# A change to a kernel

A Trainium2 kernel in raw Bass. Each change is traced through the code before it is run; then its result is given, and at the end why.

## The inputs

From the reference program:

~~~python
kernel_name = 'mk_macaron_d2_jaxref_r4_6c9dce'
~~~

The reference program's inputs, by name, type and shape:

~~~text
L0_attn_x: float32 [2, 2048, 256]
L0_attn_W_in: float32 [256, 512]
L0_attn_conv_w: float32 [256, 1, 3]
L0_attn_W_B: float32 [256, 16]
L0_attn_W_C: float32 [256, 16]
L0_attn_W_delta: float32 [256, 256]
L0_attn_delta_base: float32 [256]
L0_attn_W_tau: float32 [256, 256]
L0_attn_A_log: float32 [256, 16]
L0_attn_W_out: float32 [256, 256]
L0_ffn_w_gate: float32 [704, 256]
L0_ffn_w_up: float32 [704, 256]
L0_ffn_w_down: float32 [256, 704]
L1_attn_W_qkv: float32 [256, 3072]
L1_attn_W_o1: float32 [1024, 256]
L1_attn_W_o2: float32 [256, 256]
L1_attn_gamma: float32 [256]
L1_ffn_Wg: float32 [256, 16]
L1_ffn_bg: float32 [16]
L1_ffn_W1: float32 [16, 256, 1024]
L1_ffn_b1: float32 [16, 1024]
L1_ffn_W2: float32 [16, 1024, 256]
L1_ffn_b2: float32 [16, 256]
~~~

## The kernel

This version passes the check below. Parts that the changes do not touch are left out, as marked.

~~~python
from contextlib import ExitStack
import numpy as np
import concourse.bass as bass
from concourse import mybir
F32 = mybir.dt.float32
BF16 = mybir.dt.bfloat16
F16 = mybir.dt.float16
I32 = mybir.dt.int32
U32 = mybir.dt.uint32
ALU = mybir.AluOpType
ACT = mybir.ActivationFunctionType
AX = mybir.AxisListType
P = 128
D = 256
KD = D // P
BATCH, SEQ = 2, 2048
TOK = BATCH * SEQ
NT = TOK // P
GRP = 512
NG = TOK // GRP
# ... lines 21 to 27 left out
        self.eng, self.sem, self.base, self.n = eng, sem, 0, 0
    def start(self, base):
        self.base, self.n = base, 0
# ... lines 31 to 49 left out
    for sem in sems:
# ... lines 51 to 55 left out
def wait_apart(eng, sem, value, met):
    value = eng.to_reg(value)
    eng.wait_ge(*met)
    eng.wait_ge(sem, value)
def rows(t, size=D):
    return bass.ds(t * size, size)
# ... lines 62 to 74 left out
def norm_stats(nc, ctx, name):
    sb = lambda n, s: ctx.enter_context(nc.sbuf_tensor(f"{name}_{n}", s, F32))
    sem = lambda n: nc.alloc_semaphore(name=f"{name}_{n}")
# ... lines 78 to 82 left out
def norm_vector(nc, dve, X, n, tiles=(0, NT)):
# ... lines 84 to 87 left out
    with dve.Fori(first // 4, end // 4) as k:
        for u in range(4):
            t = k * 4 + u
            dve.bn_stats(n["stats"][:, bass.ds(t * 6, 6)], X[:, rows(t)]).then_inc(n["stats_done"], 1)
# ... lines 92 to 131 left out
def ffn_weights(nc, ident, wg_dram, wu_dram, wd_dram, parked):
    sizes = [min(P, FFN - r * P) for r in range(FT)]
    with ExitStack() as ctx:
        sb = lambda n, s: ctx.enter_context(nc.sbuf_tensor(n, s, F32))
        sem = lambda n: nc.alloc_semaphore(name=n)
# ... lines 137 to 143 left out
        turned = [ctx.enter_context(nc.psum_tensor(f"w_turned{i}", [P, 1024], F32)) for i in range(2)]
        loaded, quant, turn, copied, chain, stored, cleared = map(
# ... lines 146 to 170 left out
        def _(dve):
            c = Chain(dve, chain)
# ... lines 173 to 182 left out
        def _(pe):
            for j, (n, kind, r, size, width, at) in enumerate(jobs):
# ... lines 185 to 187 left out
                for c in range(-(-width // P)):
                    cols = min(P, width - c * P)
                    first = (n % 2) * FULL + at + c * P
                    last = pe.transpose(turned[j % 2][0:cols, c * P:c * P + size], wq[0:size, first:first + cols],
# ... lines 192 to 194 left out
        def _(act):
            act.wait_ge(cleared, 1)
            for j, (n, kind, r, size, width, at) in enumerate(jobs):
                act.wait_ge(turn, j + 1)
                for c in range(-(-width // P)):
                    cols = min(P, width - c * P)
                    if kind == "gu":
                        w, rt = divmod(r, FT)
                        dst = wguT[0:cols, c * 2 * FFN + w * FFN + rt * P:c * 2 * FFN + w * FFN + rt * P + size]
                    else:
                        dst = wdT[0:cols, c * D + r * P:c * D + (r + 1) * P]
                    last = act.copy(dst, turned[j % 2][0:cols, c * P:c * P + size])
# ... lines 207 to 216 left out
def ffn(nc, X, ident, parked, name):
    HALF = FFN // 2
    BOTH = FFN + D
    NB, NH = BOTH // QB, FFN // QB
    with ExitStack() as ctx:
        sb = lambda n, s: ctx.enter_context(nc.sbuf_tensor(f"{name}_{n}", s, F32))
        ps = lambda n: ctx.enter_context(nc.psum_tensor(f"{name}_{n}", [P, 512], F32))
        sem = lambda n: nc.alloc_semaphore(name=f"{name}_{n}")
# ... lines 225 to 235 left out
        xn_ready, rounded, xq_ready, hq_ready, x_turned, xT_ready, gate_ready, up_ready, silu_ready, h_taken, \
            h_turned, hT_ready, out_ready, added, chain = map(sem, (
                "xn_ready", "rounded", "xq_ready", "hq_ready", "x_turned", "xT_ready", "gate_ready", "up_ready",
                "silu_ready", "h_taken", "h_turned", "hT_ready", "out_ready", "added", "chain"))
# ... lines 240 to 247 left out
        def _(dve):
            norm_vector(nc, dve, X, norm)
            c = Chain(dve, chain)
            def slot(t, b, has_x, has_h):
                if has_x:
                    dve.tensor_scalar(src[:, FFN:], X[:, rows(t + 2)], norm["mean"][:, bass.ds(t + 2, 1)],
                                      norm["rstd"][:, bass.ds(t + 2, 1)], ALU.subtract, ALU.mult)\
                        .then_inc(xn_ready, 1)
                if has_h:
                    dve.wait_ge(up_ready, t + 1)
                    dve.wait_ge(silu_ready, t + 1)
                    for i in range(2):
                        cols = slice(i * HALF, (i + 1) * HALF)
                        dve.tensor_tensor(src[:, cols], silu[:, cols], up_ps[i][:, 0:HALF], ALU.mult)\
# ... lines 262 to 278 left out
            def add_back(t):
                dve.wait_ge(out_ready, t + 1)
                dve.scalar_tensor_tensor(out=X[:, rows(t)], in0=out_ps[:, 0:D], scalar=0.5,
                                         in1=X[:, rows(t)], op0=ALU.mult, op1=ALU.add).then_inc(added, 1)
# ... lines 283 to 285 left out
            dve.wait_ge(added, NT)
# ... lines 287 to 300 left out
        def _(pe):
            def slot(t, b, has_x, has_h):
# ... lines 303 to 323 left out
                if has_h:
                    wait_unless_first(pe, added, t)
# ... lines 326 to 330 left out
                    last.then_inc(out_ready, 1)
# ... lines 332 to 341 left out
        def _(act):
            norm_scalar(nc, act, norm)
            def slot(t, b, has_x, has_h):
                if has_x:
                    act.wait_ge(x_turned, t + 3)
                    wait_unless_first(act, up_ready, t + 1)
                    act.copy(xqT[:, b * D:(b + 1) * D], xT_ps[:, 0:D]).then_inc(xT_ready, 1)
# ... lines 349 to 352 left out
                if has_h:
                    act.wait_ge(h_turned, t + 1)
                    wait_unless_first(act, out_ready, t)
                    act.copy(hqT[:, 0:3 * P], hT_ps[0][:, 0:3 * P]).then_inc(hT_ready, 1)
                    rest = FFN - 5 * P
                    act.copy(hqT[:, 3 * P:5 * P], hT_ps[1][:, 0:2 * P])
                    act.copy(hqT[0:rest, 5 * P:6 * P], hT_ps[1][0:rest, 2 * P:3 * P]).then_inc(hT_ready, 1)
# ... lines 360 to 378 left out
S_N = 16
CHUNKS = SEQ // GRP
EPS_BAR = 1e-6
def mamba(nc, X, ident, dram, name="mix"):
    with ExitStack() as outer:
        keep = lambda n, s, dt=F32: outer.enter_context(nc.sbuf_tensor(f"{name}_{n}", s, dt))
        val = keep("val", [P, KD * TOK])
        gate = keep("gate", [P, KD * TOK])
        u = keep("u", [P, KD * TOK])
# ... lines 388 to 391 left out
        with ExitStack() as ctx:
            BC = ctx.enter_context(nc.sbuf_tensor(name + "_BC", [2 * S_N, TOK], F32))
            mamba_delta(nc, dram, val, u, BC, A, w_out, name + "_dt")
            mamba_scan(nc, X, ident, val, gate, u, BC, A, w_out, mean, rstd, name + "_scan")
def mamba_project(nc, X, ident, dram, val, gate, mean, rstd, name):
    with ExitStack() as ctx:
        sb = lambda n, s: ctx.enter_context(nc.sbuf_tensor(f"{name}_{n}", s, F32))
        ps = lambda n: ctx.enter_context(nc.psum_tensor(f"{name}_{n}", [P, 512], F32))
        sem = lambda n: nc.alloc_semaphore(name=f"{name}_{n}")
# ... lines 401 to 406 left out
        w_loaded, xn_ready, x_turned, xT_ready, z_ready, z_taken, kept = map(
# ... lines 408 to 414 left out
        def _(dve):
# ... lines 416 to 418 left out
            def normed(g, b):
                if not (isinstance(g, int) and g < 2):
                    dve.wait_ge(x_turned, g - 1)
                for j in range(GT):
                    t = g * GT + j
                    last = dve.tensor_scalar(xn[:, (b * GT + j) * D:(b * GT + j + 1) * D], X[:, rows(t)],
                                             norm["mean"][:, bass.ds(t, 1)], norm["rstd"][:, bass.ds(t, 1)],
# ... lines 426 to 455 left out
        def _(act):
            norm_scalar(nc, act, norm)
            def first(g, b):
# ... lines 459 to 461 left out
                for c in range(KD):
                    last = act.copy(xT[:, (b * KD + c) * GRP:(b * KD + c + 1) * GRP], xT_ps[c][:, :])
                last.then_inc(xT_ready, 1)
            def second(g, b):
                act.wait_ge(z_ready, g + 1)
                for m in range(KD):
                    act.copy(val[:, bass.ds(g * GRP + m * TOK, GRP)], z_ps[m][:, :])
                for m in range(KD):
                    last = act.activation(gate[:, bass.ds(g * GRP + m * TOK, GRP)], z_ps[KD + m][:, :], ACT.Silu)
# ... lines 471 to 473 left out
def mamba_delta(nc, dram, val, u, BC, A, w_out, name):
    with ExitStack() as ctx:
        sb = lambda n, s: ctx.enter_context(nc.sbuf_tensor(f"{name}_{n}", s, F32))
        ps = lambda n: ctx.enter_context(nc.psum_tensor(f"{name}_{n}", [P, 512], F32))
        sem = lambda n: nc.alloc_semaphore(name=f"{name}_{n}")
# ... lines 479 to 490 left out
        w_loaded, conv_chain, conv_done, u_ready, proj_ready, comb_ready, tau_ready, e_ready, one_ready, \
            ln_ready, dt_chain, delta_ready, a_ready, a_exp, dt_mag, series_step, series_ready, du_ready = map(sem, (
# ... lines 493 to 510 left out
        def _(dve):
# ... lines 512 to 514 left out
            for i, (m, b) in enumerate(PIECES):
                o = m * TOK + b * SEQ
# ... lines 517 to 528 left out
            with dve.Fori(0, NG // 2) as k:
                for b in range(2):
# ... lines 531 to 547 left out
                    for m in range(KD):
                        cols = slice(m * GRP, (m + 1) * GRP)
                        dve.scalar_tensor_tensor(out=val[:, bass.ds(g * GRP + m * TOK, GRP)],
                                                 in0=half(tau, b)[:, cols], scalar=0.0, in1=lb[:, cols],
                                                 op0=ALU.max, op1=ALU.add).then_inc(delta_ready, 1)
            dve.wait_ge(delta_ready, (NG + 2) * KD)
        @block.gpsimd
        def _(pool):
            pool.wait_ge(w_loaded, LOADS * 16)
            with pool.Fori(0, NG // 2) as k:
                for b in range(2):
                    g = k * 2 + b
                    wait_apart(pool, e_ready, PRIMED + g + 1, (w_loaded, LOADS * 16))
                    pool.tensor_scalar(half(mag, b), half(e, b), -0.5, 1.0, ALU.mult, ALU.add).then_inc(series_step, 1)
                    pool.wait_ge(series_step, g + 1)
                    pool.tensor_tensor(half(mag, b), half(mag, b), half(e, b), ALU.mult).then_inc(series_ready, 1)
                    for m in range(KD):
                        at = bass.ds(g * GRP + m * TOK, GRP)
                        wait_apart(pool, delta_ready, (g + 2) * KD + m + 1, (w_loaded, LOADS * 16))
                        pool.tensor_tensor(u[:, at], u[:, at], val[:, at], ALU.mult).then_inc(du_ready, 1)
            pool.wait_ge(du_ready, NG * KD)
        @block.tensor
        def _(pe):
            pe.wait_ge(w_loaded, LOADS * 16)
            with pe.Fori(0, NG) as g:
                pe.wait_ge(u_ready, len(PIECES))
                pe.wait_ge(comb_ready, PRIMED + g)
                x = [u[:, bass.ds(g * GRP + c * TOK, GRP)] for c in range(KD)]
                for c in range(KD):
                    pe.matmul(bc_ps[0:2 * S_N, :], w_bc[:, c * 2 * S_N:(c + 1) * 2 * S_N], x[c],
                              start=(c == 0), stop=(c == KD - 1))
                for m in range(KD):
                    for c in range(KD):
                        last = pe.matmul(comb_ps[m][:, :], w_delta[:, c * D + m * P:c * D + (m + 1) * P], x[c],
                                         start=(c == 0), stop=(c == KD - 1))
                last.then_inc(proj_ready, 1)
                pe.wait_ge(comb_ready, PRIMED + g + 1)
                pe.wait_ge(e_ready, PRIMED + g)
                for m in range(KD):
                    for c in range(KD):
                        last = pe.matmul(tau_ps[m][:, :], w_tau[:, c * D + m * P:c * D + (m + 1) * P],
                                         comb[:, c * GRP:(c + 1) * GRP], start=(c == 0), stop=(c == KD - 1))
                last.then_inc(tau_ready, 1)
        @block.scalar
        def _(act):
            prime(act, comb_ready, e_ready)
            act.wait_ge(w_loaded, LOADS * 16)
            act.activation(A[:, :], a_log[:, :], ACT.Exp).then_inc(a_exp, 1)
            for i, (m, b) in enumerate(PIECES):
                act.wait_ge(conv_done, i + 1)
                piece = u[:, m * TOK + b * SEQ:m * TOK + (b + 1) * SEQ]
                act.activation(piece, piece, ACT.Silu).then_inc(u_ready, 1)
            with act.Fori(0, NG // 2) as k:
                for b in range(2):
                    g = k * 2 + b
                    act.wait_ge(proj_ready, g + 1)
                    act.copy(BC[:, bass.ds(g * GRP, GRP)], bc_ps[0:2 * S_N, :])
                    for m in range(KD):
                        last = act.activation(comb[:, m * GRP:(m + 1) * GRP], comb_ps[m][:, :], ACT.Identity,
                                              bias=base[:, m:m + 1])
                    last.then_inc(comb_ready, 1)
                    act.wait_ge(tau_ready, g + 1)
                    act.wait_ge(delta_ready, (g + 1) * KD)
                    for m in range(KD):
                        cols = slice(m * GRP, (m + 1) * GRP)
                        act.copy(half(tau, b)[:, cols], tau_ps[m][:, :])
                        last = act.activation(half(mag, b)[:, cols], tau_ps[m][:, :], ACT.Abs)
                    last.then_inc(dt_mag, 1)
                    act.wait_ge(dt_mag, g + 1)
                    act.activation(half(e, b), half(mag, b), ACT.Exp, scale=-1.0).then_inc(e_ready, 1)
                    act.wait_ge(one_ready, g + 1)
                    act.activation(half(ln, b), half(one_e, b), ACT.Ln).then_inc(ln_ready, 1)
def mamba_scan(nc, X, ident, delta, gate, du, BC, A, w_out, mean, rstd, name):
    W = KD * GRP
    AHEAD = 2
    with ExitStack() as ctx:
        sb = lambda n, s: ctx.enter_context(nc.sbuf_tensor(f"{name}_{n}", s, F32))
        ps = lambda n: ctx.enter_context(nc.psum_tensor(f"{name}_{n}", [P, 512], F32))
        sem = lambda n: nc.alloc_semaphore(name=f"{name}_{n}")
        state, carry = sb("state", [P, KD * S_N]), sb("carry", [P, NG])
# ... lines 628 to 633 stand in the diff
        xn = sb("xn", [P, D])
# ... lines 635 to 644 stand in the diff
        def turns(eng, body):
            with eng.Fori(0, NG - 1) as g:
                body(g, False)
            body(NG - 1, True)
        @block.gpsimd
        def _(pool):
            prime(pool, *[input_ready] * AHEAD)
            c = Chain(pool, pool_chain)
# ... lines 653 to 659 stand in the diff
                    c.n += 1
                    c.link(pool.tensor_tensor(cols(tanh, b, 1), cols(tanh, b, 1), cols(den, b, 0), ALU.mult))
                    pool.wait_ge(inverse_ready, unit + 1)
                    both = lambda ap: ap.rearrange("p (m t) -> p m t", m=KD)
                    one = inv[:, b * GRP:(b + 1) * GRP].unsqueeze(1).to_broadcast([P, KD, GRP])
                    c.link(pool.tensor_tensor(both(cols(tanh, b)), both(cols(tanh, b)), one, ALU.mult))
                    pool.wait_ge(factors, unit + 1)
                    pool.tensor_tensor(cols(dub, b), cols(dub, b), cols(tanh, b), ALU.mult).then_inc(input_ready, 1)
            turns(pool, body)
        @block.scalar
        def _(act):
            act.wait_ge(set_up, 1)
            def body(g, last):
                x = [delta[:, bass.ds(g * GRP + m * TOK, GRP)] for m in range(KD)]
                for n in range(S_N):
                    b, unit = n % 2, g * S_N + n
                    a = lambda m, t: t[:, m * S_N + n:m * S_N + n + 1]
                    wait_apart(act, input_ready, unit + AHEAD - 1, (set_up, 1))
                    for m in range(KD):
                        act.activation(cols(den, b, m), x[m], ACT.Identity, scale=a(m, A), bias=eps[:, 0:1])
                    for m in range(KD):
                        act.activation(cols(tanh, b, m), x[m], ACT.Tanh, scale=a(m, half_A))
                    wait_apart(act, scanned, (unit + AHEAD - 1) * KD, (set_up, 1))
# ... lines 683 to 688 stand in the diff
            prime(dve, *[scanned] * (AHEAD * KD), *[hc_ready] * AHEAD, yg_ready, added)
            dve.memset(eps[:, :], EPS_BAR)
            dve.memset(state[:, :], 0.0)
            c = Chain(dve, chain)
            c.link(dve.memset(carry[:, :], 1.0))
            c.link(dve.memset(carry[:, :].rearrange("p (b c) -> p b c", b=BATCH)[:, :, 0:1], 0.0))
            dve.tensor_scalar(half_A[:, :], A[:, :], 0.5, None, ALU.mult).then_inc(set_up, 1)
            dve.wait_ge(set_up, 1)
            def make_input(g, n):
                b, unit = n % 2, g * S_N + n
                dve.wait_ge(bars_ready, unit + 1)
                one = inv[:, b * GRP:(b + 1) * GRP]
                dve.wait_ge(input_ready, unit + AHEAD - 1)
                dve.tensor_tensor(one, cols(den, b, 0), cols(den, b, 1), ALU.mult).then_inc(pair_ready, 1)
                dve.scalar_tensor_tensor(out=cols(tanh, b), in0=cols(a_bar, b), scalar=1.0,
# ... lines 704 to 715 stand in the diff
                dve.wait_ge(hc_ready, unit + AHEAD)
                for m in range(KD):
                    at = m * S_N + n
                    dve.tensor_tensor_scan(cols(hs, 0, m), cols(a_bar, b, m), cols(dub, b, m),
                                           state[:, at:at + 1], ALU.mult, ALU.add).then_inc(scanned, 1)
                dve.wait_ge(c_ready, unit + 1)
                if n >= 2:
                    dve.wait_ge(summed, unit - 1)
                dve.wait_ge(scanned, (unit + AHEAD + 1) * KD)
                for m in range(KD):
                    at = m * S_N + n
                    dve.tensor_copy(state[:, at:at + 1], hs[:, (m + 1) * GRP - 1:(m + 1) * GRP])
                    done = dve.tensor_tensor(cols(hc, b, m), cols(hs, 0, m), c_ps[b][:, :], ALU.mult)
                done.then_inc(hc_ready, 1)
            def add_out(g):
                dve.wait_ge(out_ready, g + 1)
                for j in range(GT):
                    t = g * GT + j
                    dve.wait_ge(added, PRIMED + t)
                    dve.tensor_scalar(xn[:, :], X[:, rows(t)], mean[:, bass.ds(t, 1)],
                                      rstd[:, bass.ds(t, 1)], ALU.subtract, ALU.mult).then_inc(xn_chain, 1)
                    dve.wait_ge(xn_chain, t * 2 + 1)
                    dve.tensor_tensor(xn[:, :], xn[:, :], X[:, rows(t)], ALU.add).then_inc(xn_chain, 1)
                    dve.wait_ge(xn_chain, t * 2 + 2)
                    dve.tensor_tensor(X[:, rows(t)], xn[:, :], out_ps[j // 2][:, (j % 2) * D:(j % 2 + 1) * D],
                                      ALU.add).then_inc(added, 1)
            def body(g, last, out_of_before):
                c.start(2 + g)
                dve.wait_ge(hc_ready, g * S_N + AHEAD)
                c.link(dve.tensor_scalar(state[:, :], state[:, :], carry[:, bass.ds(g, 1)], None, ALU.mult))
                for n in range(S_N):
                    if n + 1 < S_N:
                        make_input(g, n + 1)
                    elif not last:
                        make_input(g + 1, 0)
                    recur(g, n)
                    if n == 1 and out_of_before:
                        add_out(g - 1)
                dve.wait_ge(summed, (g + 1) * S_N)
                for m in range(KD):
                    done = dve.tensor_tensor(cols(yg, 0, m), y_ps[m][:, :],
                                             gate[:, bass.ds(g * GRP + m * TOK, GRP)], ALU.mult)
                done.then_inc(yg_ready, 1)
            make_input(0, 0)
            body(0, False, False)
            with dve.Fori(1, NG - 1) as g:
                body(g, False, True)
            body(NG - 1, True, True)
            add_out(NG - 1)
            dve.wait_ge(added, PRIMED + NT)
        @block.tensor
        def _(pe):
            select = lambda n: ident[0:2 * S_N, n:n + 1].to_broadcast([2 * S_N, P])
            def spread_b(g, n):
                pe.matmul(b_ps[n % 2][:, :], select(n), BC[:, bass.ds(g * GRP, GRP)], start=True, stop=True)\
                    .then_inc(b_ready, 1)
            def spread_c(g, n):
                pe.matmul(c_ps[n % 2][:, :], select(S_N + n), BC[:, bass.ds(g * GRP, GRP)], start=True, stop=True)\
                    .then_inc(c_ready, 1)
            def body(g, last):
                pe.wait_ge(yg_ready, PRIMED + g)
                for n in range(S_N):
                    unit = g * S_N + n
                    ahead = (g, n + AHEAD) if n + AHEAD < S_N else None if last else (g + 1, n + AHEAD - S_N)
                    if ahead:
                        wait_apart(pe, factors, unit + 1, (set_up, 1))
                        spread_b(*ahead)
                    pe.wait_ge(hc_ready, unit + AHEAD + 1)
                    for m in range(KD):
                        done = pe.matmul(y_ps[m][:, :], ident[:, :], cols(hc, n % 2, m),
                                         start=(n == 0), stop=(n == S_N - 1))
                    done.then_inc(summed, 1)
                    if ahead:
                        wait_apart(pe, hc_ready, unit + AHEAD + 1, (set_up, 1))
                        spread_c(*ahead)
                pe.wait_ge(yg_ready, PRIMED + g + 1)
                pe.wait_ge(added, PRIMED + g * GT)
                for j in range(GT):
                    for c in range(KD):
                        done = pe.matmul(out_ps[j // 2][:, (j % 2) * D:(j % 2 + 1) * D],
                                         yg[:, c * GRP + j * P:c * GRP + (j + 1) * P],
                                         w_out[:, c * D:(c + 1) * D], start=(c == 0), stop=(c == KD - 1))
                done.then_inc(out_ready, 1)
            for n in range(AHEAD):
                spread_b(0, n)
                spread_c(0, n)
            turns(pe, body)
EXPERTS, HID = 16, 1024
CAP = TOK // EXPERTS
CT = CAP // P
HT = HID // P
OUTSIDE = 1 << 20
def moe(nc, X, ident, dram, name):
    slots_in = nc.dram_tensor(f"{name}_slots_in", (TOK, D), F32, kind="Internal").ap()
    slots_out = nc.dram_tensor(f"{name}_slots_out", (TOK, D), F32, kind="Internal").ap()
    with ExitStack() as outer:
        keep = lambda n, s, dt=F32: outer.enter_context(nc.sbuf_tensor(f"{name}_{n}", s, dt))
        ksem = lambda n: nc.alloc_semaphore(name=f"{name}_{n}")
        wide = keep("wide", [P, NT * D])
        weight = keep("weight", [P, NT])
        put, get = keep("put", [P, NT], U32), keep("get", [P, NT], U32)
        w1, w2 = keep("w1", [P, 2 * KD * HID]), keep("w2", [P, 2 * HT * D])
        b1, b2 = keep("b1", [P, 2 * HT]), keep("b2", [P, 2 * D])
        w_loaded = [ksem("w_loaded0"), ksem("w_loaded1")]
        def load_expert(sp, e, b):
            sp.dma_start(w1[:, b * KD * HID:(b + 1) * KD * HID].rearrange("p (c n) -> p c n", c=KD),
                         dram["W1"][bass.ds(e, 1)].rearrange("e (c p) n -> p (e c) n", p=P)).then_inc(w_loaded[b], 16)
            sp.dma_start(w2[:, b * HT * D:(b + 1) * HT * D].rearrange("p (c n) -> p c n", c=HT),
                         dram["W2"][bass.ds(e, 1)].rearrange("e (c p) n -> p (e c) n", p=P)).then_inc(w_loaded[b], 16)
            sp.dma_start(b1[:, b * HT:(b + 1) * HT], dram["b1"][bass.ds(e, 1)].rearrange("e (c p) -> p (e c)", p=P),
                         allow_slow_non_contiguous=True).then_inc(w_loaded[b], 16)
            sp.dma_start(b2[:, b * D:(b + 1) * D], dram["b2"][bass.ds(e, 1)].to_broadcast([P, D]))\
                .then_inc(w_loaded[b], 16)
        moe_route(nc, X, ident, dram, wide, weight, put, get, slots_in, load_expert, name + "_route")
        moe_experts(nc, ident, w1, w2, b1, b2, w_loaded, load_expert, slots_in, slots_out, name + "_exp")
        moe_combine(nc, X, wide, weight, get, slots_out, name + "_comb")
def moe_route(nc, X, ident, dram, wide, weight, put, get, slots_in, load_expert, name):
    NE = NT * EXPERTS
    with ExitStack() as ctx:
        sb = lambda n, s, dt=F32: ctx.enter_context(nc.sbuf_tensor(f"{name}_{n}", s, dt))
        ps = lambda n: ctx.enter_context(nc.psum_tensor(f"{name}_{n}", [P, 512], F32))
        sem = lambda n: nc.alloc_semaphore(name=f"{name}_{n}")
        norm = norm_stats(nc, ctx, name)
        wg, bg = sb("wg", [P, KD * EXPERTS]), sb("bg", [P, EXPERTS])
        zero = sb("zero", [P, D])
        xs, xT = sb("xs", [P, 2 * D]), sb("xT", [P, 2 * D])
        logits, exps = sb("logits", [P, NE]), sb("exps", [P, NE])
        best, total = sb("best", [P, NT]), sb("total", [P, NT])
        is_best, expert_of = sb("is_best", [P, NE]), sb("expert_of", [P, NT])
        number = sb("number", [P, NE])
        onehot, onehot16 = sb("onehot", [P, NE]), sb("onehot16", [P, NE], BF16)
        before, ones = sb("before", [P, P], BF16), sb("ones", [P, P], BF16)
        carry, tile_sum, run = sb("carry", [P, NE]), sb("tile_sum", [P, NE]), sb("run", [P, NE])
        place = sb("place", [P, NT])
        kept, lost = sb("kept", [P, NT]), sb("lost", [P, NT])
        xT_ps = [ps("xT0"), ps("xT1")]
        logit_ps = [ps("logit0"), ps("logit1")]
        place_ps, sum_ps = ps("place_ps"), ps("sum_ps")
        w_loaded, zero_set, zeroed, made, xn_ready, xs_ready, x_turned, xT_ready, logit_ready, logit_taken, \
            chain, shifted, exp_ready, hot_ready, placed, put_ready, sent = map(sem, (
                "w_loaded", "zero_set", "zeroed", "made", "xn_ready", "xs_ready", "x_turned", "xT_ready",
                "logit_ready", "logit_taken", "chain", "shifted", "exp_ready", "hot_ready", "placed",
                "put_ready", "sent"))
        te = lambda ap: ap.rearrange("p (t e) -> p t e", e=EXPERTS)
        block = ctx.enter_context(nc.Block())
        @block.sync
        def _(sp):
            sp.dma_start(wg[:, :].rearrange("p (c e) -> p c e", c=KD),
# ... lines 864 to 873 left out
        def _(pool):
# ... lines 875 to 883 left out
            for t in range(NT):
                pool.indirect_dma_start(slots_in, bass.IndirectOffsetOnAxis(ap=put[:, t:t + 1], axis=0),
                                        wide[:, t * D:(t + 1) * D], None,
                                        bounds_check=TOK - 1, oob_is_err=False).then_inc(sent, 16)
            pool.wait_ge(sent, NT * 16)
        @block.vector
        def _(dve):
            prime(dve, logit_taken)
            norm_vector(nc, dve, X, norm)
            with dve.Fori(0, NT // 4) as k:
                for u in range(4):
                    t = k * 4 + u
                    dve.tensor_scalar(wide[:, rows(t)], X[:, rows(t)], norm["mean"][:, bass.ds(t, 1)],
                                      norm["rstd"][:, bass.ds(t, 1)], ALU.subtract, ALU.mult).then_inc(xn_ready, 1)
            dve.wait_ge(w_loaded, 2 * 16)
            with dve.Fori(0, NT // 2) as k:
                for b in range(2):
                    t = k * 2 + b
                    dve.wait_ge(logit_ready, PRIMED + t + 1)
                    dve.tensor_tensor(logits[:, bass.ds(t * EXPERTS, EXPERTS)], logit_ps[b][:, 0:EXPERTS],
                                      bg[:, :], ALU.add).then_inc(logit_taken, 1)
            dve.wait_ge(logit_taken, PRIMED + NT)
            c = Chain(dve, chain)
# ... lines 907 to 934 left out
            c.link(dve.tensor_scalar(get[:, :], place[:, :], float(TOK - 1), None, ALU.min))
# ... lines 936 to 963 left out
        def _(act):
            norm_scalar(nc, act, norm)
            def first(t, b):
# ... lines 967 to 969 left out
                act.copy(xs[:, b * D:(b + 1) * D], wide[:, rows(t)]).then_inc(xs_ready, 1)
            def second(t, b):
# ... lines 972 to 974 left out
                act.copy(xT[:, b * D:(b + 1) * D], xT_ps[b][:, 0:D]).then_inc(xT_ready, 1)
# ... lines 976 to 978 left out
def moe_experts(nc, ident, w1, w2, b1, b2, w_loaded, load_expert, slots_in, slots_out, name):
    with ExitStack() as ctx:
        sb = lambda n, s: ctx.enter_context(nc.sbuf_tensor(f"{name}_{n}", s, F32))
        ps = lambda n: ctx.enter_context(nc.psum_tensor(f"{name}_{n}", [P, 512], F32))
        sem = lambda n: nc.alloc_semaphore(name=f"{name}_{n}")
# ... lines 984 to 991 left out
        x_turned, xT_ready, h_ready, relu_ready, y_ready, y_taken = map(sem, (
            "x_turned", "xT_ready", "h_ready", "relu_ready", "y_ready", "y_taken"))
        block = ctx.enter_context(nc.Block())
        def load_x(sp, e, b):
            sp.dma_start(x[:, b * CT * D:(b + 1) * CT * D].rearrange("p (s d) -> p s d", d=D),
                         slots_in[bass.ds(e * CAP, CAP), :].rearrange("(s p) d -> p s d", p=P))\
# ... lines 998 to 1010 left out
        def _(pool):
            with pool.Fori(0, EXPERTS // 2) as k:
                for b in range(2):
                    e = k * 2 + b
                    pool.wait_ge(y_taken, PRIMED + e + 1)
                    pool.dma_start(slots_out[bass.ds(e * CAP, CAP), :].rearrange("(s p) d -> p s d", p=P),
# ... lines 1017 to 1065 left out
        def _(act):
            prime(act, xT_ready)
            def take_x(e):
                act.wait_ge(x_turned, e + 1)
                act.wait_ge(h_ready, PRIMED + e * HT)
                act.copy(xT[:, :], xT_ps[:, :]).then_inc(xT_ready, 1)
# ... lines 1072 to 1101 left out
def moe_combine(nc, X, wide, weight, get, slots_out, name):
    PARTS = 4
    with ExitStack() as ctx:
        fetched = [nc.alloc_semaphore(name=f"{name}_fetched{i}") for i in range(PARTS)]
        added = nc.alloc_semaphore(name=f"{name}_added")
        block = ctx.enter_context(nc.Block())
        @block.gpsimd
        def _(pool):
            for t in range(NT):
                pool.indirect_dma_start(wide[:, t * D:(t + 1) * D], None, slots_out,
                                        bass.IndirectOffsetOnAxis(ap=get[:, t:t + 1], axis=0))\
                    .then_inc(fetched[t * PARTS // NT], 16)
        @block.vector
        def _(dve):
            for i in range(PARTS):
                dve.wait_ge(fetched[i], NT // PARTS * 16)
                with dve.Fori(i * NT // PARTS, (i + 1) * NT // PARTS) as t:
                    dve.scalar_tensor_tensor(out=X[:, rows(t)], in0=wide[:, rows(t)], scalar=weight[:, bass.ds(t, 1)],
                                             in1=X[:, rows(t)], op0=ALU.mult, op1=ALU.add).then_inc(added, 1)
            dve.wait_ge(added, NT)
HEADS, HEAD = 16, 64
PAIR = 2 * HEAD
# ... lines 1124 to 1139 left out
def attention(nc, X, ident, dram, rope, name="att"):
    with ExitStack() as outer:
        keep = lambda n, s, dt=F32: outer.enter_context(nc.sbuf_tensor(f"{name}_{n}", s, dt))
        unit, per_unit, soft = keep("unit", [P, 3]), keep("per_unit", [P, 3]), keep("soft", [P, 1])
        attention_units(nc, ident, dram, unit, per_unit, soft, name + "_units")
        for b in range(BATCH):
            with ExitStack() as ctx:
                acc = ctx.enter_context(nc.sbuf_tensor(f"{name}_acc{b}", [P, QT * D], F32))
                with ExitStack() as inner:
# ... lines 1149 to 1151 left out
                    attention_heads(nc, ident, dram, rope, xh, xl, unit, per_unit, soft, acc, f"{name}_b{b}")
                attention_out(nc, X, ident, dram, acc, b, f"{name}_out{b}")
def attention_units(nc, ident, dram, unit, per_unit, soft, name):
    with ExitStack() as ctx:
        sb = lambda n, s: ctx.enter_context(nc.sbuf_tensor(f"{name}_{n}", s, F32))
        ps = lambda n: ctx.enter_context(nc.psum_tensor(f"{name}_{n}", [P, 512], F32))
        sem = lambda n: nc.alloc_semaphore(name=f"{name}_{n}")
# ... lines 1159 to 1163 left out
        peaks_ready, turned, diagonal_ready, spread, chain = map(
            sem, ("peaks_ready", "turned", "diagonal_ready", "spread", "chain"))
# ... lines 1166 to 1172 left out
        def _(dve):
            k = Chain(dve, chain)
# ... lines 1175 to 1189 left out
            k.link(dve.tensor_copy(unit[:, :], spread_ps[:, 0:3]))
            k.link(dve.reciprocal(per_unit[:, :], unit[:, :]))
            k.link(dve.tensor_tensor(soft[:, :], unit[:, 0:1], unit[:, 1:2], ALU.mult))
# ... lines 1193 to 1199 left out
def attention_norm(nc, X, ident, xh, xl, batch, name):
    T0 = batch * QT
    with ExitStack() as ctx:
        sb = lambda n, s: ctx.enter_context(nc.sbuf_tensor(f"{name}_{n}", s, F32))
        ps = lambda n: ctx.enter_context(nc.psum_tensor(f"{name}_{n}", [P, 512], F32))
        sem = lambda n: nc.alloc_semaphore(name=f"{name}_{n}")
# ... lines 1206 to 1208 left out
        xn_ready, x_turned, xh_ready, xl_ready = map(sem, ("xn_ready", "x_turned", "xh_ready", "xl_ready"))
# ... lines 1210 to 1242 left out
        def _(act):
            norm_scalar(nc, act, norm, (T0, T0 + QT))
            for t in range(QT):
                act.wait_ge(x_turned, t + 1)
                for c in range(KD):
                    last = act.copy(xh[:, c * SEQ + t * P:c * SEQ + (t + 1) * P], xT_ps[t % 2][:, c * P:(c + 1) * P])
# ... lines 1249 to 1267 left out
    earlier = [SIDE[u] for u in sorted(SIDE) if u < v and exists(SIDE[u])]
# ... lines 1269 to 1280 left out
def attention_heads(nc, ident, dram, rope, xh, xl, unit, per_unit, soft, acc, name):
    with ExitStack() as ctx:
        sb = lambda n, s, dt=F32: ctx.enter_context(nc.sbuf_tensor(f"{name}_{n}", s, dt))
        ps = lambda n, w=512: ctx.enter_context(nc.psum_tensor(f"{name}_{n}", [P, w], F32))
        sem = lambda n: nc.alloc_semaphore(name=f"{name}_{n}")
# ... lines 1286 to 1312 left out
        masks, w_step, w_split, qk_projected, raw_ready, rope_step, roped, v_projected, v_high, v_ready, scored, \
            found, maxed, expd, p_turned, high_ready, low_ready, p_done, part_taken, chain, lows, shares, shared, \
            joined, \
            join_step, normed, h_turned, hT_ready, o_ready, added = map(sem, (
                "masks", "w_step", "w_split", "qk_projected", "raw_ready", "rope_step", "roped", "v_projected",
                "v_high", "v_ready", "scored", "found", "maxed", "expd", "p_turned", "high_ready", "low_ready",
                "p_done", "part_taken", "chain", "lows", "shares", "shared", "joined", "join_step", "normed", "h_turned",
                "hT_ready", "o_ready", "added"))
# ... lines 1321 to 1352 left out
        def _(sp):
            def turn(t, b, _, kind):
# ... lines 1355 to 1357 left out
                for w in range(3):
                    sp.dma_start(w_pair[:, w * KD * PAIR:(w + 1) * KD * PAIR].rearrange("p (c n) -> p c n", c=KD),
                                 dram["W_qkv"][:, bass.ds((t + 1) * PAIR + w * INNER, PAIR)]
# ... lines 1361 to 1370 left out
                sp.dma_start(wo[:, (1 - b) * D:(2 - b) * D], dram["W_o1"][bass.ds((t + 1) * PAIR, PAIR), :])\
# ... lines 1372 to 1456 left out
        def _(pe):
# ... lines 1458 to 1470 left out
            def side(t, b, loads, job, before, bank):
# ... lines 1472 to 1479 left out
                elif what == "out":
                    pe.wait_ge(added, out_count(t, i + 1))
                elif what == "v of the turn before":
                    wait_unless_first(pe, v_ready, v_count(t, 0))
                elif what == "out of the turn before":
                    pe.wait_ge(added, out_count(t, 0))
                what, i = job
                if what == "qk":
# ... lines 1488 to 1490 left out
                    for c in range(KD):
                        tokens = slice(c * SEQ + i % CH * GRP, c * SEQ + (i % CH + 1) * GRP)
                        cols = slice((w * KD + c) * PAIR, (w * KD + c + 1) * PAIR)
                        pe.matmul(side_ps[:, :], wh[:, cols], xh[:, tokens], start=(c == 0), stop=False)
                        pe.matmul(side_ps[:, :], wh[:, cols], xl[:, tokens], start=False, stop=False)
                        last = pe.matmul(side_ps[:, :], wl[:, cols], xh[:, tokens], start=False, stop=(c == KD - 1))
                    last.then_inc(qk_projected, 1)
                elif what == "v":
                    for j in range(GT):
                        out = side_ps[:, j * P:(j + 1) * P]
                        for c in range(KD):
                            tokens = slice(c * SEQ + (i * GT + j) * P, c * SEQ + (i * GT + j + 1) * P)
                            cols = slice((2 * KD + c) * PAIR, (2 * KD + c + 1) * PAIR)
                            pe.matmul(out, xh[:, tokens], wh[:, cols], start=(c == 0), stop=False)
                            pe.matmul(out, xh[:, tokens], wl[:, cols], start=False, stop=False)
                            last = pe.matmul(out, xl[:, tokens], wh[:, cols], start=False, stop=(c == KD - 1))
# ... lines 1507 to 1571 left out
        def _(act):
# ... lines 1573 to 1585 left out
            def side(t, b, side_ps, what, i):
                if what == "qk":
# ... lines 1588 to 1590 left out
                    act.copy(raw[:, r * GRP:(r + 1) * GRP], side_ps[:, :]).then_inc(raw_ready, 1)
                elif what == "v":
# ... lines 1593 to 1596 left out
                    act.copy(vh[:, at:at + GRP], side_ps[:, :]).then_inc(v_high, 1)
                elif what == "turn":
                    act.wait_ge(h_turned, turn_count(t, i + 1))
                    act.wait_ge(o_ready, out_count(t, 2 * (i - 1) if i >= 2 else 0))
                    act.copy(headsT[:, i % 2 * GRP:(i % 2 + 1) * GRP], side_ps[:, :]).then_inc(hT_ready, 1)
            def high_part(t, m):
                wait_unless_first(act, p_done, piece(t, m - 1))
                for c in range(banks_of(m)):
# ... lines 1605 to 1607 left out
                    act.copy(prob_high[:, at:at + width], turn_ps[c][:, 0:width]).then_inc(high_ready, 3 - banks_of(m))
# ... lines 1609 to 1617 left out
        def _(dve):
            dve.memset(acc[:, :], 0.0).then_inc(added, PRIMED)
            dve.wait_ge(tables, 32)
            c, cr = Chain(dve, chain), Chain(dve, rope_step)
# ... lines 1622 to 1645 left out
            def side(t, b, side_ps, what, i):
# ... lines 1647 to 1651 left out
                elif what == "out":
                    dve.wait_ge(o_ready, out_count(t, i + 1))
                    dve.wait_ge(added, out_count(t, 0))
                    at = slice(i * 2 * D, (i + 1) * 2 * D)
                    dve.tensor_tensor(acc[:, at], acc[:, at], side_ps[:, :], ALU.add).then_inc(added, 1)
# ... lines 1657 to 1688 left out
            def join_sums(t, h, group):
# ... lines 1690 to 1695 left out
                else:
                    dve.wait_ge(chain, n * STEPS + A_STEPS + (3, 4, 5, 6)[group - 1])
# ... lines 1698 to 1705 left out
                elif group == 3:
                    steps = (dve.tensor_scalar(inv[:, :], inv[:, :], unit[:, 2:3], None, ALU.mult),)
# ... lines 1708 to 1711 left out
                for step in steps:
                    step.then_inc(chain, 1)
            in_turns(dve, turn)
            dve.wait_ge(added, out_count(PAIRS, OUT_JOBS))
def attention_out(nc, X, ident, dram, acc, batch, name):
    T0 = batch * QT
    with ExitStack() as ctx:
        sb = lambda n, s: ctx.enter_context(nc.sbuf_tensor(f"{name}_{n}", s, F32))
        ps = lambda n: ctx.enter_context(nc.psum_tensor(f"{name}_{n}", [P, 512], F32))
        sem = lambda n: nc.alloc_semaphore(name=f"{name}_{n}")
# ... lines 1722 to 1727 left out
        w_loaded, r_ready, r_turned, rT_ready, y_ready, y_taken, stats_ready, mv_ready, std_ready, chain, added, shift_ready, \
            y_normed, y_scaled = map(sem, ("w_loaded", "r_ready", "r_turned", "rT_ready", "y_ready", "y_taken", "stats_ready", "mv_ready",
                  "std_ready", "chain", "added", "shift_ready", "y_normed", "y_scaled"))
# ... lines 1731 to 1738 left out
        def _(act):
# ... lines 1740 to 1743 left out
            def second(t, b):
# ... lines 1745 to 1747 left out
                act.copy(rT[:, b * D:(b + 1) * D], rT_ps[b][:, 0:D]).then_inc(rT_ready, 1)
# ... lines 1749 to 1777 left out
        def _(dve):
            prime(dve, y_taken)
            dve.memset(eps[:, :], LN_EPS)
            with dve.Fori(0, QT // 2) as k:
                for b in range(2):
                    t = k * 2 + b
                    dve.wait_ge(y_ready, PRIMED + t + 1)
                    dve.bn_stats(stats[:, bass.ds(t * 6, 6)], y_ps[b][:, 0:D]).then_inc(stats_ready, 1)
# ... lines 1786 to 1789 left out
            c = Chain(dve, chain)
# ... lines 1791 to 1806 left out
            for g in range(steps + 1):
# ... lines 1808 to 1812 left out
                if g >= 1:
                    dve.wait_ge(y_scaled, g)
                    at = slice((T0 + (g - 1) * GT) * D, (T0 + g * GT) * D)
                    dve.tensor_tensor(X[:, at], X[:, at], y[:, (g - 1) * GT * D:g * GT * D], ALU.add)\
                        .then_inc(added, 1)
            dve.wait_ge(added, steps)
def macaron(nc, dram, rope, out):
    with ExitStack() as ctx:
        keep = lambda n, s: ctx.enter_context(nc.sbuf_tensor(n, s, F32))
# ... lines 1822 to 1853 left out
~~~

## The check

Each version is built for the chip and then run in the instruction-level simulator with its race detector on. The run must end, and the outputs must be finite and agree with the reference within bounds. A version can fail by a data race, a semaphore race, a deadlock, NaN or inf, wrong values, a read of memory that it has not written, or a refusal by the build. The simulator fills memory that was never written with NaN and refuses most reads of bytes that still belong to an earlier tile.

## Change 1, to the kernel above

~~~diff
--- before.py
+++ after.py
@@ -628,6 +628,7 @@
         eps = sb("eps_bar", [P, 1])
         half_A = sb("half_A", [P, KD * S_N])
         a_bar, tanh, den = (sb(n, [P, AHEAD * W]) for n in ("a_bar", "tanh", "den"))
+        b_row = sb("b_row", [P, AHEAD * GRP])
         dub, inv = sb("dub", [P, AHEAD * W]), sb("inv", [P, AHEAD * GRP])
         hs, hc = sb("h", [P, W]), sb("hc", [P, AHEAD * W])
         yg = sb("yg", [P, W])
@@ -635,10 +636,10 @@
         b_ps, c_ps = [ps("b0"), ps("b1")], [ps("c0"), ps("c1")]
         y_ps, out_ps = [ps("y0"), ps("y1")], [ps("o0"), ps("o1")]
         set_up, b_ready, c_ready, bars_ready, pair_ready, factors, input_ready, scanned, hc_ready, summed, \
-            yg_ready, out_ready, added, chain, xn_chain, pool_chain, expm1_ready, inverse_ready = map(sem, (
+            yg_ready, out_ready, added, chain, xn_chain, pool_chain, expm1_ready, inverse_ready, b_copied = map(sem, (
                 "set_up", "b_ready", "c_ready", "bars_ready", "pair_ready", "factors", "input_ready", "scanned",
                 "hc_ready", "summed", "yg_ready", "out_ready", "added", "chain", "xn_chain", "pool_chain",
-                "expm1_ready", "inverse_ready"))
+                "expm1_ready", "inverse_ready", "b_copied"))
         block = ctx.enter_context(nc.Block())
         cols = lambda buf, b, m=None: (buf[:, b * W:(b + 1) * W] if m is None
                                        else buf[:, b * W + m * GRP:b * W + (m + 1) * GRP])
@@ -653,7 +654,12 @@
             def body(g, last):
                 for n in range(S_N):
                     b, unit = n % 2, g * S_N + n
-                    c.start(unit * 3)
+                    c.start(unit * 4)
+                    pool.wait_ge(b_copied, unit + 1)
+                    wait_apart(pool, scanned, (unit + AHEAD - 1) * KD, (set_up, 1))
+                    pool.tensor_tensor(cols(dub, b, 1), du[:, bass.ds(g * GRP + TOK, GRP)],
+                                       b_row[:, b * GRP:(b + 1) * GRP], ALU.mult).then_inc(pool_chain, 1)
+                    c.n += 1
                     pool.wait_ge(expm1_ready, unit + 1)
                     pool.tensor_tensor(cols(tanh, b, 0), cols(tanh, b, 0), cols(den, b, 1), ALU.mult)\
                         .then_inc(pool_chain, 1)
@@ -683,6 +689,8 @@
                     for m in range(KD):
                         done = act.activation(cols(a_bar, b, m), x[m], ACT.Exp, scale=a(m, A))
                     done.then_inc(bars_ready, 1)
+                    act.wait_ge(b_ready, unit + 1)
+                    act.copy(b_row[:, b * GRP:(b + 1) * GRP], b_ps[b][:, :]).then_inc(b_copied, 1)
             turns(act, body)
         @block.vector
         def _(dve):
@@ -704,12 +712,10 @@
                                          in1=cols(tanh, b), op0=ALU.add, op1=ALU.mult).then_inc(expm1_ready, 1)
                 dve.wait_ge(pair_ready, unit + 1)
                 dve.reciprocal(one, one).then_inc(inverse_ready, 1)
-                dve.wait_ge(b_ready, unit + 1)
+                dve.wait_ge(b_copied, unit + 1)
                 dve.wait_ge(scanned, (unit + AHEAD - 1) * KD)
-                for m in range(KD):
-                    done = dve.tensor_tensor(cols(dub, b, m), du[:, bass.ds(g * GRP + m * TOK, GRP)],
-                                             b_ps[b][:, :], ALU.mult)
-                done.then_inc(factors, 1)
+                dve.tensor_tensor(cols(dub, b, 0), du[:, bass.ds(g * GRP, GRP)], b_ps[b][:, :], ALU.mult)\
+                    .then_inc(factors, 1)
             def recur(g, n):
                 b, unit = n % 2, g * S_N + n
                 dve.wait_ge(input_ready, unit + AHEAD + 1)
~~~

### Trace

1. The diff, hunk by hunk.
- Hunk 1: new SBUF tensor `b_row`, fp32, [128, 2·512], two slots.
- Hunk 2: new semaphore `b_copied`.
- Hunk 3 (pool): chain base `unit * 4`; waits on `b_copied` and `scanned`; new product `cols(dub, b, 1) = du[m=1] * b_row[b]`, incrementing `pool_chain`; `c.n += 1`.
- Hunk 4 (act): after the Exp, waits `b_ready >= unit + 1`, copies `b_ps[b]` into `b_row[b]`, increments `b_copied`.
- Hunk 5 (dve): the wait on `b_ready` becomes a wait on `b_copied`; only the m=0 product remains, still incrementing `factors` once.

2. Space and legality. `b_row` adds 4 KiB per partition; the total cannot be formed because allocations are left out. The pool product has three SBUF operands, so the GpSimd ban on PSUM is respected. The act copy reads PSUM in fp32 and writes SBUF. Shapes are [128, 512] throughout. `g * GRP + TOK` equals the old index at m=1. All new operands are legal.

3. Chain count. The body of `Chain.link` is left out. Printed increments of `pool_chain` per unit: the new product, the `tanh(b,0)` product, and two links, four in total, matching `unit * 4`. After two `c.n += 1`, n is 2 before the first link. Unit 0 ends at 4, the base of unit 1; unit 127 has base 508 and ends at 512. The old count of 3 matched `unit * 3` in the same way. The count is consistent.

4. Does the new product complete before the final pool product reads `cols(dub, b)`? It has no direct wait. If `link` waits for base+n after incrementing, the first link waits for `unit*4 + 3`, which needs all three increments, the new product among them. With both operands on the same partitions, the Trainium skill, "GPSIMD Engine Reference", also has each core work its own 16 partitions through its share in turn; its warning concerns cross-core reads, which do not occur here. The chain covers this read.

5. PSUM bank `b_ps[b]` now has three users. PE writes, act reads after `act.wait_ge(b_ready, unit + 1)`, and dve reads after `dve.wait_ge(b_copied, unit + 1)`, which fires on completion of the copy. The Trainium skill, "PSUM — Partial Sum Buffer", says two engines reading one bank at once collide, and this wait separates them. The next PE write, `spread_b` for unit+2, follows `wait_apart(pe, factors, unit + 1, ...)`. `factors` comes from the dve read, which follows the copy. Unit 0: b_ready 1, b_copied 1, factors 1, then the write for unit 2. Act's copy for unit 2 waits b_ready 3. The three accesses form a line.

6. First read of `b_row`: pool waits `b_copied >= unit + 1`, and act wrote slot b under that name. Written before read at every unit.

7. Reuse of `b_row[b]`. Act's copy at unit u overwrites what pool read at u−2. Act begins the unit with `wait_apart(act, input_ready, unit + AHEAD - 1, ...)`, value u+1. `input_ready` is primed by `[input_ready] * AHEAD`; the passing dve wait `unit + AHEAD + 1` implies a primed value of 2, and pool's unit k brings it to k+3. So u+1 means unit u−2 is finished. At u=2 the value is 3 (unit 0); at u=127 it is 128 (unit 125). That increment sits on the final pool product, issued after the chain waits of step 4, so the earlier read of `b_row` is complete. The slot is free in time.

8. Overwrite of `cols(dub, b, 1)` by pool. Earlier readers are the scan at u−2 and pool's own final product at u−2. `scanned` is primed to 4 and unit k brings it to 4 + 2(k+1). The wait `(u+1)*2` at u=2 is 6, both scans of unit 0; at u=127 it is 256 = 4 + 2·126, unit 125. At u=0 and 1 the values 2 and 4 are met by priming. Those scans followed `input_ready` of u−2, so pool's own earlier write is ordered too. This is the same value dve used for that write before. `du` was produced in the previous block and is only read here.

9. The meaning of `factors` narrows to m=0. Its waiters are pool (final product, needs m=0 from dve, m=1 from itself) and PE (step 5). The removed loop carried no wait apart from `b_ready`, now implied by `b_copied`. The scan of `dub(b, 1)` still waits on `input_ready`. Nothing is left uncovered.

10. Can a cycle form? Act's copy at u needs `spread_b(u)`, which PE issues at its unit u−2 after `factors >= u−1` and, in queue order, after `hc_ready` for unit u−3. Dve order is make_input(0), make_input(1), recur(0), make_input(2), recur(1), and so on. `factors` u−1 comes from make_input(u−2), and recur(u−3) follows it directly; both precede make_input(u), the waiter on `b_copied` u+1. Pool at u needs `b_copied` u+1 and the scan of u−2, which precedes make_input(u) and needs pool's unit u−2. Act's unit u also needs pool u−2 and scan u−2. Act delays `bars_ready` for u+1 until copy u, which depends only on earlier items. Units 0 and 1 are spread in the PE prologue.

11. Group boundary. For u=16 and 17, `spread_b` is issued at PE units 14 and 15 of group 0, before `pe.wait_ge(yg_ready, PRIMED + g + 1)`. make_input(16) runs before recur(15); the `spread_b` at PE unit 14 needs only recur(13) and `factors` 15. For u=18, PE must finish the group-0 output: `yg_ready` comes at the end of dve body 0, before make_input(17). `added >= PRIMED + g*GT` comes from `add_out(g - 1)` in the prior body. On the last group `spread_b` totals 128, equal to act's last wait of 128. No wait depends on something behind it.

12. Semaphore races. `b_copied` has one producer, act, with in-order increments; the Trainium skill, "PSUM — Partial Sum Buffer", gives ScalarE a strict FIFO queue. Can `b_ready` run ahead of act's wait? It can reach u+2 at most while act waits for u+1, all increments from PE matmuls, which complete in order. On `pool_chain`, two increments are in flight before the first link, but its wait is for the total of three, so no partial count is used. Pool's first wait on `scanned` (value 2) is met by two of dve's four priming increments, as act's identical wait is; all come from one engine and guard no data at that unit. The lines of `prime` are left out.

13. Values. The copy is fp32 to fp32, and the product is the same fp32 multiply on another engine, so results should match the passing version.

14. Weighing. No fault was found. The riskiest new access is act's overwrite of `b_row[b]` against pool's read two units earlier, closed by `wait_apart(act, input_ready, unit + AHEAD - 1, (set_up, 1))` with the pool chain. Next is the shared read of `b_ps[b]`, closed by `dve.wait_ge(b_copied, unit + 1)`. Residual risks are SBUF space and the register use of the extra `wait_apart` in pool's sixteen-unit loop body, neither decidable from the printed lines. The version is expected to pass.

Verdict before the run: it passes the check (chance of passing: 80 in 100).

### Result

The version passed the check.

## Why change 1 passed

A near version failed with a data race:

~~~text
PsumBankConflict: PSUM bank conflict (core 0): DVE READ(mix_scan_b0) and the earlier Activation READ(mix_scan_b0) both use PSUM bank 0, partitions 0-31, and nothing orders them: the earlier instruction is Activation instruction #362 and engine DVE is only synchronized with Activation instructions through #361.
Prior Instruction I-2653 : ACT TensorCopy wait:S[mix_scan_b_ready]>=R[Activation_tmp_2626] out=[dt.float32@mix_scan_b_row_set:[[1024, 128], [1, 512]]] in=[dt.float32@mix_scan_b0_set:[[512, 128], [1, 512]]]  update:S[mix_scan_b_copied]++1
[cut]
~~~

From that version to this one:

~~~diff
--- before.py
+++ after.py
@@ -713,5 +713,5 @@
                 dve.wait_ge(pair_ready, unit + 1)
                 dve.reciprocal(one, one).then_inc(inverse_ready, 1)
-                dve.wait_ge(b_ready, unit + 1)
+                dve.wait_ge(b_copied, unit + 1)
                 dve.wait_ge(scanned, (unit + AHEAD - 1) * KD)
                 dve.tensor_tensor(cols(dub, b, 0), du[:, bass.ds(g * GRP, GRP)], b_ps[b][:, :], ALU.mult)\
@@ -785,5 +785,4 @@
                     ahead = (g, n + AHEAD) if n + AHEAD < S_N else None if last else (g + 1, n + AHEAD - S_N)
                     if ahead:
-                        pe.wait_ge(b_copied, unit + 1)
                         wait_apart(pe, factors, unit + 1, (set_up, 1))
                         spread_b(*ahead)
~~~

The weak point is `b_ps[b]`, which now has two readers: act's `act.copy(b_row[...], b_ps[b][:, :])` and dve's product into `cols(dub, b, 0)`. The deciding rule is in the Trainium skill, "PSUM — Partial Sum Buffer": two engines on one bank and quadrant at once collide, and a ScalarE read against a VectorE read counts. The message applies the same rule.

The line that keeps it right is `dve.wait_ge(b_copied, unit + 1)`. `b_copied` is incremented on the copy itself, so dve reads only after the copy completes. PE rewrites the bank after `wait_apart(pe, factors, unit + 1, (set_up, 1))`, and `factors` comes from that dve read. The order is write, act read, dve read, next write.

The near version had `dve.wait_ge(b_ready, unit + 1)`, so one matmul increment released both readers. Its message names that pair: I-2653, the ACT copy from `mix_scan_b0` updating `b_copied`, and a DVE read of the same bank. DVE was synchronized only through Activation #361, likely the Exp carrying `bars_ready`, one short of the copy at #362. In the kernel before the change, the `b_ready` wait was enough because dve was the bank's only reader. Neither version was run on a chip.

The trace in hindsight. The forecast was right. Step 5 decided it: it named the read-against-read collision on `b_ps[b]` and closed it with `dve.wait_ge(b_copied, unit + 1)`. Step 14 ranked that access second, yet the near version failed there.

Step 11 is false in one phrase: "`add_out(g - 1)` in the prior body". It runs in dve's body for group g itself, at `n == 1`; for g = 0 priming meets the wait. No cycle follows.

Steps 3, 4 and 7 rested on the left-out `Chain.link`, and steps 7, 8 and 12 on the left-out `prime`. The pass settles SBUF space, register use and the chain count of 4 for the build and simulator only.

To carry over. When a change adds a ScalarE read of a PSUM bank and quadrant that VectorE already reads, check that something orders the two reads, as one reader's wait on the other's completion semaphore does here. Both waiting on the matmul's semaphore leaves them unordered.
